# A change to a kernel

A Trainium2 kernel in raw Bass. Each change is traced through the code before it is run; then its result is given, and at the end why.

## The inputs

From the reference program:

~~~python
kernel_name = 'mk_audio_tower_d1_tok_audfeat2048_r4_898000'
~~~

The reference program's inputs, by name, type and shape:

~~~text
x: float32 [64, 750, 1]
L0_tok_W: float32 [512, 128]
L0_tok_b: float32 [512]
L0_attn_Wq: float32 [512, 2048]
L0_attn_bq: float32 [2048]
L0_attn_Wk: float32 [512, 2048]
L0_attn_bk: float32 [2048]
L0_attn_Wv: float32 [512, 2048]
L0_attn_bv: float32 [2048]
L0_attn_Wo: float32 [2048, 512]
L0_attn_bo: float32 [512]
L0_ffn_gate_w: float32 [2816, 512]
L0_ffn_down_w: float32 [512, 1408]
L0_ffn_gate_norm_w: float32 [512]
L0_ffn_down_norm_w: float32 [1408]
~~~

## The kernel

This version passes the check below. Parts that the changes do not touch are left out, as marked.

~~~python
from contextlib import ExitStack
import numpy as np
import concourse.bass as bass
from concourse import mybir
F32 = mybir.dt.float32
F32R = mybir.dt.float32r
BF16 = mybir.dt.bfloat16
ALU = mybir.AluOpType
ACT = mybir.ActivationFunctionType
AX = mybir.AxisListType
P = 128
B, SEQ = 64, 750
PATCH = 128
HOP = PATCH // 2
T = (SEQ - PATCH) // HOP + 1
N = B * T
NT = N // P
D = 512
KT = D // P
H = 16
DH = 128
PAIRS = H // 2
INTER = 1408
FT = INTER // P
EPS = 1e-5
SCALE = float(np.float32(1.0) / np.sqrt(np.float32(DH)))
MAGIC = 12582912.0
MASKED = -1.0e30
UNIT = 1024
GATE_UNITS = FT
DOWN_UNITS = (FT + 1) // 2
HALF_B = B // 2
GROUPS = (12, 10, 10)
GROUP_OFF = (0, 12, 22)
ROWS = tuple(T * g for g in GROUPS)
PACKED = (0, ROWS[0], ROWS[0] + ROWS[1])
R = ROWS[0]
HALF_N = T * HALF_B
TH = N // 2
STEP = ("s0", "s1", "fold_k", "s2", "s3", "fold_v", "t0", "t1", "turn", "t2", "t3", "bias_v",
        "o0", "o1", "k0", "o2", "o3", "k1", "k2", "k3", "v0", "v1", "v2", "w0", "w1", "w2")
BANK = {use: n % 3 for n, use in enumerate(STEP)}
QSTEP = ("turn_q", "fold_q", "q0", "q1", "q2", "q3")
QBANK = {use: n % 3 for n, use in enumerate(QSTEP)}
UNITS_FROM = 2
# ... lines 46 to 53 left out
def build(nc, x, tok_w, tok_b, wq, bq, wk, bk, wv, bv, wo, bo, gate_w, down_w, gate_g, down_g, mask, ident, out):
    with ExitStack() as ctx:
        def sb(name, shape, dt=F32):
            return ctx.enter_context(nc.sbuf_tensor(name, shape, dt))
        def sem(name):
            return ctx.enter_context(nc.semaphore(name))
        acc = ctx.enter_context(nc.psum_tensor("acc", [P, NT, D], F32))
        ring = ctx.enter_context(nc.psum_tensor("ring", [P, 3, 512], F32))
# ... lines 62 to 65 left out
        ones = sb("ones", [P, P])
        neg_half = sb("neg_half", [P, NT])
        bias_cols = sb("bias_cols", [P, 3 * H])
        pair_bias = sb("pair_bias", [P, 2, 2])
        tok_b_all = sb("tok_b_all", [P, D])
        res_b_all = sb("res_b_all", [P, D])
        centred = sb("centred", [P, KT, P + 2])
        stats = sb("stats", [P, NT, 6])
        moments = sb("moments", [P, NT, 2])
        var_eps = sb("var_eps", [P, NT])
        rstd = sb("rstd", [P, NT])
# ... lines 77 to 114 left out
        w_deq = sb("w_deq", [P, 2])
# ... lines 116 to 127 left out
        def in_queries(cols, dt=F32):
            words = cols if dt == F32 else cols // 2
            v = queries[:, taken[0]:taken[0] + words]
            taken[0] += words
            return v if dt == F32 else v.bitcast(dt)
        h2 = in_queries(NT * D).rearrange("p (t d) -> p t d", d=D)
        y_ln = in_queries(NT * D).rearrange("p (t d) -> p t d", d=D)
        result = y_ln
        q_in = in_queries(NT * D, BF16).rearrange("p (t d) -> p t d", d=D)
        q_in_t = in_queries(2 * D, BF16).rearrange("p (s d) -> p s d", d=D)
        sig = in_queries(2 * D).rearrange("p (s d) -> p s d", d=D)
        upper = gate_raw[:, :, :].rearrange("p u n -> p (u n)")[:, GATE_UNITS * UNIT // 2:]
        hid = upper[:, 0:2 * INTER].rearrange("p (s n) -> p s n", n=INTER)
        hid_q = upper[:, 2 * INTER:3 * INTER].bitcast(BF16).rearrange("p (s n) -> p s n", n=INTER)
        hid_t = upper[:, 3 * INTER:4 * INTER].bitcast(BF16).rearrange("p (s n) -> p s n", n=INTER)
        norms = wkv_sb[:, :, :, :].rearrange("p a k n -> p (a k n)")
        gate_g_all, down_g_all = norms[:, 0:D], norms[:, D:D + INTER]
        stats2 = sb("stats2", [P, NT, 6])
        moments2 = sb("moments2", [P, NT, 2])
        c_in = {n: sb(f"in_{n}", [P, NT]) for n in ("var", "rstd", "sq", "ms", "rms", "amax", "clip", "inv", "scale", "deq")}
        c_hid = {n: sb(f"hid_{n}", [P, NT]) for n in ("sq", "ms", "rms", "amax", "clip", "inv", "scale", "deq")}
        ld_x, ld_id, ld_tokw, ld_tokb, ld_mask, ld_bias, ld_rows = (sem(f"ld_{n}") for n in (
            "x", "id", "tokw", "tokb", "mask", "bias", "rows"))
        ld_wq = [sem(f"ld_wq{n}") for n in range(2)]
        ld_wk, ld_wv, ld_wo = (sem(f"ld_{n}") for n in ("wk", "wv", "wo"))
        ld_gate, ld_down, st_out = sem("ld_gate"), sem("ld_down"), sem("st_out")
        ring_clear, const_sb, neg_half_sb, row_sum_set, wdeq_sb, deq_sb = (
            sem(n) for n in ("ring_clear", "const_sb", "neg_half_sb", "row_sum_set", "wdeq_sb", "deq_sb"))
        w_turned, pt_turned, tok_mean, emb_ready, emb_opened, bias_turned, scaled_turned, rstd_spread, rstd_turned = (
            sem(n) for n in ("w_turned", "pt_turned", "tok_mean", "emb_ready", "emb_opened", "bias_turned", "scaled_turned",
                             "rstd_spread", "rstd_turned"))
        wt_emb_sb, pt_raw_sb, centred_sb, h_emb_sb, stats_sb, moments_sb, var_sb, rstd_sb = (
            sem(n) for n in ("wt_emb_sb", "pt_raw_sb", "centred_sb", "h_emb_sb", "stats_sb", "moments_sb",
                             "var_sb", "rstd_sb"))
        scaled_sb, diag_sb, pt_hi_sb, pt_lo_sb, rstd_all_sb, rstd_group_sb, bias_sb, id16_sb, mask_sb, resb_sb = (
            sem(n) for n in ("scaled_sb", "diag_sb", "pt_hi_sb", "pt_lo_sb", "rstd_all_sb", "rstd_group_sb",
                             "bias_sb", "id16_sb", "mask_sb", "resb_sb"))
        foldq_ready, foldq_sb, turnq_ready, aqhi_sb, aqlo_sb, q_ready, q_biased, q_sb = (sem(n) for n in (
            "foldq_ready", "foldq_sb", "turnq_ready", "aqhi_sb", "aqlo_sb", "q_ready", "q_biased", "q_sb"))
        s_ready, max_sb, exp_sb, inv_sb, probs_sb, t_ready, t_sb = (sem(n) for n in (
# ... lines 168 to 174 left out
        abs_sb, abs_two_sb, sums_ready, mean_sb, clip_sb, wscale_sb, scaled_w, tern_sb, wt_ready, wt_sb = (
            sem(n) for n in ("abs_sb", "abs_two_sb", "sums_ready", "mean_sb", "clip_sb", "wscale_sb",
                             "scaled_w", "tern_sb", "wt_ready", "wt_sb"))
        h2_sb, chain, in_var_sb, in_rstd_sb, y_sb, in_sq_sb, in_ms_sb, in_rms_sb, in_v_sb, q_in_sb = (
            sem(n) for n in ("h2_sb", "chain", "in_var_sb", "in_rstd_sb", "y_sb", "in_sq_sb", "in_ms_sb",
                             "in_rms_sb", "in_v_sb", "q_in_sb"))
        qt_ready, qt_sb, glu_ready, sig_sb, gated_sb, hid_sb, hid_sq_sb, hid_g_sb = (sem(n) for n in (
            "qt_ready", "qt_sb", "glu_ready", "sig_sb", "gated_sb", "hid_sb", "hid_sq_sb", "hid_g_sb"))
        hid_ms_sb, hid_rms_sb, hid_v_sb, hid_q_sb, ht_ready, ht_sb, down_ready, result_sb = (sem(n) for n in (
            "hid_ms_sb", "hid_rms_sb", "hid_v_sb", "hid_q_sb", "ht_ready", "ht_sb", "down_ready", "result_sb"))
        rstd_packed_sb, ptg_sb, ld_norms, acc_final = (sem(n) for n in ("rstd_packed_sb", "ptg_sb", "ld_norms", "acc_final"))
        def tb(ap, b0, nb):
            return ap.rearrange("p (t b) -> p t b", b=B)[:, :, b0:b0 + nb]
# ... lines 188 to 191 left out
        def chunk(i, n):
            return bass.ds(i * 2 * DH, 2 * DH) if not isinstance(i, int) else slice(i * 2 * DH, (i + 1) * 2 * DH)
# ... lines 194 to 199 left out
        def _(sp):
# ... lines 201 to 206 left out
            with nc.allow_non_contiguous_dma(reason="512 words of the embedding's bias, one per partition"):
                sp.dma_start(tok_wb[:, :, P:P + 1], tok_b.rearrange("(k p a) -> p k a", p=P, a=1)).then_inc(ld_tokw, 16)
            sp.dma_start(tok_b_all[:, :], tok_b.rearrange("(a d) -> a d", a=1).to_broadcast([P, D])).then_inc(ld_tokb, 16)
            wq_v = wq.rearrange("(k p) n -> p k n", p=P)
            wk_v = wk.rearrange("(k p) n -> p k n", p=P)
# ... lines 212 to 214 left out
                sp.dma_start(wq_sb[:, n, :, :], wq_v[:, :, chunk(n, 2)]).then_inc(ld_wq[n], 16)
            for n, bias in enumerate((bq, bk, bv)):
                sp.dma_start(bias_rows[n * H:(n + 1) * H, :], bias.rearrange("(h d) -> h d", d=DH)).then_inc(ld_bias, 16)
            sp.dma_start(mask32[:, :], mask).then_inc(ld_mask, 16)
            with sp.Fori(1, PAIRS // 2) as i:
                for n in range(2):
                    sp.wait_ge(foldq_ready, 2 * i + (n - 1))
                    sp.dma_start(wq_sb[:, n, :, :], wq_v[:, :, chunk(2 * i + n, 2)]).then_inc(ld_wq[n], 16)
            sp.dma_start(wk_sb[:, :, :], wk_v[:, :, chunk(0, 2)]).then_inc(ld_wk, 16)
            sp.dma_start(wv_sb[:, :, :], wv_v[:, :, chunk(0, 2)]).then_inc(ld_wv, 16)
            sp.dma_start(wo_sb[:, :, :], wo_v[:, 0:2, :]).then_inc(ld_wo, 16)
            sp.dma_start(res_b_all[:, :], bo.rearrange("(a d) -> a d", a=1).to_broadcast([P, D])).then_inc(ld_rows, 16)
            for u in range(0, GATE_UNITS):
                sp.dma_start(gate_raw[:, u, :].rearrange("p (r n) -> p r n", n=D),
                             gate_w.rearrange("(r u p) n -> p u r n", p=P, r=2)[:, u, :, :]).then_inc(ld_gate, 16)
# ... lines 230 to 252 left out
        def _(pe):
            read = {bank: (ring_clear, 1) for bank in range(3)}
            def take(bank, then_read):
                pe.wait_ge(*read[bank])
                read[bank] = then_read
                return ring[:, bank, :]
# ... lines 259 to 294 left out
            for t in range(NT):
                pe.matmul(acc[:, t, :], pt_raw[:, t * P:(t + 1) * P], w_t, start=True, stop=False)\
                    .then_inc(emb_opened, 1)
            pe.wait_ge(scaled_sb, NT)
            for bank, tiles in ((2, range(4)), (0, range(4, NT))):
                r = take(bank, (pt_lo_sb, 1 if bank == 2 else 2))
                for t in tiles:
                    m = pe.transpose(r[:, (t % 4) * P:(t % 4 + 1) * P], scaled[:, t, :], id32[:, :])
                m.then_inc(scaled_turned, 1)
            pe.wait_ge(diag_sb, NT)
            for bank, tiles in ((1, range(4)), (2, range(4, NT))):
                r = take(bank, (rstd_all_sb, bank))
# ... lines 307 to 441 left out
            def step(i, first=False, last=False):
                left = [] if first else [(h, t) for h in range(2) for t in range(NT)]
                def projections(k):
                    for _ in range(min(k, len(left))):
                        m = project(i - 1, *left.pop(0))
                        if not left:
                            m.then_inc(proj_done, 1)
                scores(i, 0)
                projections(1)
                scores(i, 1)
                projections(1)
                if not last:
                    fold_k(i + 1)
                scores(i, 2)
                projections(1)
                scores(i, 3)
                projections(1)
                if not last:
                    fold_v(i + 1)
                projections(1)
                turn_probs(i, 0)
                projections(1)
                turn_probs(i, 1)
                if not last:
                    turn_folds(i + 1)
                projections(1)
                turn_probs(i, 2)
                projections(1)
                turn_probs(i, 3)
                if not last:
                    spread_bias_v(i + 1)
                projections(2)
                weigh(i, 0)
                weigh(i, 1)
                if not last:
                    keys(i + 1, 0)
                weigh(i, 2)
                weigh(i, 3)
                if not last:
                    for n in range(1, 4):
                        keys(i + 1, n)
                    for n in range(3):
                        values(i + 1, n)
# ... lines 485 to 522 left out
            def turn_input(t):
                pe.wait_ge(q_in_sb, t + 1)
                take(0, (qt_sb, t + 1))
                for k in range(KT):
                    m = pe.transpose(ring16[:, 0, k * P:(k + 1) * P], q_in[:, t, k * P:(k + 1) * P], id16[:, :])
                m.then_inc(qt_ready, 1)
            def gate_up(t, c):
                n = 3 * t + c
                if n >= 2:
                    pe.wait_ge(hid_sb, n - 1)
                else:
                    pe.wait_ge(h2_sb, NT)
                if c == 0:
                    pe.wait_ge(qt_sb, t + 1)
                tiles = min(4, FT - 4 * c)
                for r in range(2):
                    dst = acc[:, 2 * (n % 2) + r, 0:tiles * P].rearrange("p (u n) -> p u n", n=P)
                    for k in range(KT):
                        m = pe.matmul(dst, q_in_t[:, t % 2, k * P:(k + 1) * P], gate_v[:, 4 * c:4 * c + tiles, k, r, :],
                                      start=(k == 0), stop=(k == KT - 1))
                    m.then_inc(glu_ready, 1)
            def turn_hidden(t):
                pe.wait_ge(hid_q_sb, t + 1)
                for bank, tiles in ((1, range(8)), (2, range(8, FT))):
                    take(bank, (ht_sb, 2 * t + bank))
                    for f in tiles:
                        m = pe.transpose(ring16[:, bank, f % 8 * P:(f % 8 + 1) * P],
                                         hid_q[:, t % 2, f * P:(f + 1) * P], id16[:, :])
                    m.then_inc(ht_ready, 1)
            def down(t):
                pe.wait_ge(ht_sb, 2 * t + 2)
                if t > 0:
                    pe.wait_ge(result_sb, t)
                for f in range(FT):
                    m = pe.matmul(acc[:, 4, :], hid_t[:, t % 2, f * P:(f + 1) * P], down_t[:, f * D:(f + 1) * D],
                                  start=(f == 0), stop=(f == FT - 1))
                m.then_inc(down_ready, 1)
            pe.wait_ge(wt_sb, turned + 2)
            turn_input(0)
            for t in range(NT):
                for c in range(3):
                    gate_up(t, c)
                if t + 1 < NT:
                    turn_input(t + 1)
                if t > 0:
                    turn_hidden(t - 1)
                    down(t - 1)
            turn_hidden(NT - 1)
            down(NT - 1)
        @block.scalar
        def _(act):
            def copy(dst, src, scale=1.0, bias=0.0):
                return act.activation(dst, src, ACT.Copy, scale=scale, bias=bias)
            for bank, cols in ((1, slice(0, 4 * P)), (2, slice(4 * P, N))):
                act.wait_ge(pt_turned, bank)
                copy(pt_raw[:, cols], ring[:, bank, 0:cols.stop - cols.start]).then_inc(pt_raw_sb, 1)
            act.wait_ge(bias_turned, 1)
            for n in range(3):
# ... lines 581 to 653 left out
            def step(i, last=False):
                exponentials(i, 0)
                exponentials(i, 1)
                if not last:
                    keep_fold(i + 1, 0)
                exponentials(i, 2)
                exponentials(i, 3)
                if not last:
                    keep_fold(i + 1, 1)
                keep_turned_probs(i, 0)
                keep_turned_probs(i, 1)
                if not last:
                    keep_turned(i + 1)
                keep_turned_probs(i, 2)
                keep_turned_probs(i, 3)
                if not last:
                    keep_bias_v(i + 1)
                keep_weighted(i, 0)
                keep_weighted(i, 1)
                if not last:
                    keep_keys(i + 1, 0)
                keep_weighted(i, 2)
                keep_weighted(i, 3)
                if not last:
                    for n in range(1, 4):
                        keep_keys(i + 1, n)
            def scale_gate(u):
                copy(gate_raw[:, span(u, 1), :], gate_raw[:, span(u, 1), :], scale=w_scale[:, 0:1], bias=MAGIC)\
                    .then_inc(scaled_w, 1)
            def scale_down(u, width=UNIT):
                unit = down_raw[:, span(u * UNIT, width)]
                copy(unit, unit, scale=w_scale[:, 1:2], bias=MAGIC).then_inc(scaled_w, 1)
# ... lines 686 to 703 left out
            scale_gate(GATE_UNITS - 1)
            scale_down(DOWN_UNITS - 1, UNIT // 2)
            step(PAIRS - 1, last=True)
            for t in range(NT):
                act.wait_ge(y_sb, t + 1)
                act.activation(q_in[:, t, :], y_ln[:, t, :], ACT.Square, accum_out=c_in["sq"][:, t:t + 1])\
                    .then_inc(in_sq_sb, 1)
            for t in range(NT):
                act.wait_ge(in_v_sb, t + 1)
                copy(q_in[:, t, :], y_ln[:, t, :], bias=-MAGIC).then_inc(q_in_sb, 1)
            def gates(t):
                for c in range(3):
                    n, w = 3 * t + c, min(4, FT - 4 * c) * P
                    act.wait_ge(glu_ready, 2 * n + 1)
                    if n >= 2:
                        act.wait_ge(gated_sb, n - 1)
                        act.wait_ge(hid_sb, n - 1)
                    act.activation(sig[:, n % 2, 0:w], acc[:, 2 * (n % 2), 0:w], ACT.Sigmoid,
                                   scale=c_in["deq"][:, t:t + 1]).then_inc(sig_sb, 1)
                act.wait_ge(hid_sb, 3 * t + 3)
                if t >= 2:
                    act.wait_ge(ht_ready, 2 * t - 2)
                act.activation(hid_q[:, t % 2, :], hid[:, t % 2, :], ACT.Square, accum_out=c_hid["sq"][:, t:t + 1])\
                    .then_inc(hid_sq_sb, 1)
            def round_hidden(t):
                act.wait_ge(hid_v_sb, t + 1)
                copy(hid_q[:, t % 2, :], hid[:, t % 2, :], bias=-MAGIC).then_inc(hid_q_sb, 1)
            act.wait_ge(deq_sb, 1)
            for t in range(NT):
                gates(t)
                if t > 0:
                    round_hidden(t - 1)
            round_hidden(NT - 1)
        @block.gpsimd
        def _(pool):
            pool.memset(ones[:, :], 1.0).then_inc(const_sb, 1)
            pool.memset(mean_w[:, :], 1.0 / D).then_inc(const_sb, 1)
            pool.memset(neg_half[:, :], -0.5).then_inc(neg_half_sb, 1)
            pool.wait_ge(neg_half_sb, 1)
            pool.wait_ge(var_sb, 1)
            pool.tensor_tensor(rstd[:, :], var_eps[:, :], neg_half[:, :], ALU.pow).then_inc(rstd_sb, 1)
            for part, (dst, src) in enumerate(((ptg_hi, pt_hi), (ptg_lo, pt_lo))):
                pool.wait_ge((pt_hi_sb, pt_lo_sb)[part], 2)
                for half in range(2):
                    for g, nb in enumerate(GROUPS):
                        pool.tensor_copy(dst[:, packed(half, g)].rearrange("p (t b) -> p t b", b=nb),
                                         tb(src[:, :], group_b0(half, g), nb)).then_inc(ptg_sb, 1)
            def take_queries(i):
                src = queries[:, span(i * 2 * N, 2 * N)].rearrange("p (h t b) -> p h t b", h=2, b=B)
                for half in range(2):
                    for g, nb in enumerate(GROUPS):
                        b0 = group_b0(half, g)
                        pool.tensor_copy(q_pair[:, :, packed(half, g)].rearrange("p h (t b) -> p h t b", b=nb),
                                         src[:, :, :, b0:b0 + nb]).then_inc(qpair_sb, 1)
            def take_biases(i):
                for n, col in enumerate((H + 2 * i + 2, 2 * H + 2 * i)):
                    pool.tensor_copy(pair_bias[:, n, :], bias_cols[:, span(col, 2)]).then_inc(pairb_sb, 1)
            def split_wo(i):
                pool.tensor_copy(wo_hi[:, :, :], wo_sb[:, :, :]).then_inc(wohi_sb, 1)
                pool.wait_ge(wohi_sb, i + 1)
                pool.tensor_tensor(wo_lo[:, :, :], wo_sb[:, :, :], wo_hi[:, :, :].bitcast(F32), ALU.subtract)\
                    .then_inc(wolo_sb, 1)
            pool.wait_ge(q_sb, 4 * PAIRS)
            take_queries(0)
            take_biases(0)
            pool.wait_ge(ld_wo, 16)
            split_wo(0)
            with pool.Fori(1, PAIRS) as i:
                pool.wait_ge(s_ready, 4 * i)
                take_queries(i)
                pool.wait_ge(proj_done, i)
                pool.wait_ge(ld_wo, 16 * i + 16)
                take_biases(i)
                split_wo(i)
            pool.wait_ge(in_var_sb, 1)
            pool.tensor_tensor(c_in["rstd"][:, :], c_in["var"][:, :], neg_half[:, :], ALU.pow).then_inc(in_rstd_sb, 1)
            pool.wait_ge(in_ms_sb, 1)
            pool.tensor_tensor(c_in["rms"][:, :], c_in["ms"][:, :], neg_half[:, :], ALU.pow).then_inc(in_rms_sb, 1)
            pool.wait_ge(ld_norms, 32)
            for t in range(NT):
                pool.wait_ge(hid_sq_sb, t + 1)
                pool.tensor_tensor(hid[:, t % 2, :], hid[:, t % 2, :], down_g_all, ALU.mult).then_inc(hid_g_sb, 1)
                pool.wait_ge(hid_ms_sb, t + 1)
                pool.tensor_tensor(c_hid["rms"][:, t:t + 1], c_hid["ms"][:, t:t + 1], neg_half[:, 0:1], ALU.pow)\
                    .then_inc(hid_rms_sb, 1)
        @block.vector
        def _(dve):
            done = [0]
            def linked(ins):
                done[0] += 1
                ins.then_inc(chain, 1)
                dve.wait_ge(chain, done[0])
            linked(dve.memset(tok_wb[:, :, P + 1:P + 2], 0.0))
            dve.memset(row_sum[:, :, :], 1.0).then_inc(row_sum_set, 1)
# ... lines 798 to 889 left out
            def step(i, last=False):
                maxima(i, 0)
                maxima(i, 1)
                normalise(i, 0)
                maxima(i, 2)
                normalise(i, 1)
                maxima(i, 3)
                normalise(i, 2)
                normalise(i, 3)
                if not last:
                    turned_rest(i + 1)
                weighted_rest(i, 0)
                weighted_rest(i, 1)
                if not last:
                    finish_keys(i + 1, 0)
                weighted_rest(i, 2)
                weighted_rest(i, 3)
                if not last:
                    for n in range(1, 4):
                        finish_keys(i + 1, n)
                    for n in range(3):
                        finish_values(i + 1, n)
# ... lines 912 to 920 left out
            def keep_turned_unit(n, dst, count, cols=UNIT):
                dve.wait_ge(wt_ready, count)
                dve.tensor_scalar(dst, ring16[:, BANK[f"w{n}"], 0:cols], -1.0, None, ALU.max).then_inc(wt_sb, 1)
# ... lines 924 to 935 left out
                finish_keys(0, n)
            for n in range(3):
                finish_values(0, n)
            dve.wait_ge(ld_rows, 16)
            dve.tensor_tensor(res_b_all[:, :], res_b_all[:, :], tok_b_all[:, :], ALU.add).then_inc(resb_sb, 1)
            dve.wait_ge(ld_gate, 16 * GATE_UNITS)
            dve.wait_ge(row_sum_set, 1)
            step(0)
            for n in range(4):
# ... lines 945 to 970 left out
            step(PAIRS - 1, last=True)
            keep_turned_unit(0, gate_t[:, (GATE_UNITS - 1) * UNIT:GATE_UNITS * UNIT], c + 1)
            keep_turned_unit(2, down_t[:, (DOWN_UNITS - 1) * UNIT:FT * D], c + 2, cols=UNIT // 2)
            dve.wait_ge(resb_sb, 1)
            for t in range(NT):
                dve.wait_ge(acc_final, t + 1)
                dve.tensor_tensor(h2[:, t, :], acc[:, t, :], res_b_all[:, :], ALU.add).then_inc(h2_sb, 1)
            for t in range(NT):
                dve.wait_ge(h2_sb, t + 1)
                linked(dve.bn_stats(stats2[:, t, :], h2[:, t, :]))
            for t in range(NT):
                linked(dve.bn_aggr(moments2[:, t, :], stats2[:, t, :]))
            dve.tensor_scalar(c_in["var"][:, :], moments2[:, :, 1], EPS, None, ALU.add).then_inc(in_var_sb, 1)
            dve.wait_ge(in_rstd_sb, 1)
            for t in range(NT):
                dve.tensor_scalar(y_ln[:, t, :], h2[:, t, :], moments2[:, t, 0:1], c_in["rstd"][:, t:t + 1],
                                  ALU.subtract, ALU.mult).then_inc(y_sb, 1)
            dve.wait_ge(in_sq_sb, NT)
            dve.tensor_scalar(c_in["ms"][:, :], c_in["sq"][:, :], 1.0 / D, EPS, ALU.mult, ALU.add).then_inc(in_ms_sb, 1)
            dve.wait_ge(in_rms_sb, 1)
            dve.wait_ge(ld_norms, 32)
            for t in range(NT):
                linked(dve.scalar_tensor_tensor(y_ln[:, t, :], y_ln[:, t, :], c_in["rms"][:, t:t + 1],
                                                gate_g_all, ALU.mult, ALU.mult))
            linked(dve.tensor_reduce(c_in["amax"][:, :], y_ln, AX.X, ALU.max, apply_absolute_value=True))
            linked(dve.tensor_scalar(c_in["clip"][:, :], c_in["amax"][:, :], 1e-5, None, ALU.max))
            linked(dve.reciprocal(c_in["inv"][:, :], c_in["clip"][:, :]))
            linked(dve.tensor_scalar(c_in["scale"][:, :], c_in["inv"][:, :], 127.0, None, ALU.mult))
            for t in range(NT):
                dve.tensor_scalar(y_ln[:, t, :], y_ln[:, t, :], c_in["scale"][:, t:t + 1], MAGIC, ALU.mult, ALU.add)\
                    .then_inc(in_v_sb, 1)
            dve.wait_ge(wdeq_sb, 1)
            dve.tensor_scalar(c_in["deq"][:, :], c_in["clip"][:, :], w_deq[:, 0:1], None, ALU.mult).then_inc(deq_sb, 1)
            def keep_input(t):
                dve.wait_ge(qt_ready, t + 1)
                dve.tensor_scalar(q_in_t[:, t % 2, :], ring16[:, 0, 0:D], 127.0, -128.0, ALU.min, ALU.max)\
                    .then_inc(qt_sb, 1)
            def gated(t):
                deq = c_in["deq"][:, t:t + 1]
                for c in range(3):
                    n, w = 3 * t + c, min(4, FT - 4 * c) * P
                    s = sig[:, n % 2, 0:w]
                    dve.wait_ge(sig_sb, n + 1)
                    dve.scalar_tensor_tensor(s, acc[:, 2 * (n % 2), 0:w], deq, s, ALU.mult, ALU.mult)\
                        .then_inc(gated_sb, 1)
                    dve.wait_ge(gated_sb, n + 1)
                    dve.wait_ge(glu_ready, 2 * n + 2)
                    if t >= 2 and c == 0:
                        dve.wait_ge(hid_q_sb, t - 1)
                    dve.scalar_tensor_tensor(hid[:, t % 2, 512 * c:512 * c + w], acc[:, 2 * (n % 2) + 1, 0:w], deq, s,
                                             ALU.mult, ALU.mult).then_inc(hid_sb, 1)
            def quantise_hidden(t):
                c = {k: v[:, t:t + 1] for k, v in c_hid.items()}
                h = hid[:, t % 2, :]
                dve.wait_ge(hid_sq_sb, t + 1)
                dve.tensor_scalar(c["ms"], c["sq"], 1.0 / INTER, EPS, ALU.mult, ALU.add).then_inc(hid_ms_sb, 1)
                dve.wait_ge(hid_g_sb, t + 1)
                linked(dve.tensor_reduce(c["amax"], h, AX.X, ALU.max, apply_absolute_value=True))
                dve.wait_ge(hid_rms_sb, t + 1)
                linked(dve.tensor_scalar(c["clip"], c["amax"], c["rms"], 1e-5, ALU.mult, ALU.max))
                linked(dve.reciprocal(c["inv"], c["clip"]))
                linked(dve.tensor_scalar(c["scale"], c["inv"], c["rms"], 127.0, ALU.mult, ALU.mult))
                dve.tensor_scalar(h, h, c["scale"], MAGIC, ALU.mult, ALU.add).then_inc(hid_v_sb, 1)
                linked(dve.tensor_scalar(c["deq"], c["clip"], w_deq[:, 1:2], None, ALU.mult))
            def keep_hidden(t):
                for bank, lo, hi in ((1, 0, 8 * P), (2, 8 * P, INTER)):
                    dve.wait_ge(ht_ready, 2 * t + bank)
                    if t >= 2:
                        dve.wait_ge(down_ready, t - 1)
                    dve.tensor_scalar(hid_t[:, t % 2, lo:hi], ring16[:, bank, 0:hi - lo], 127.0, -128.0,
                                      ALU.min, ALU.max).then_inc(ht_sb, 1)
            def finish(t):
                dve.wait_ge(down_ready, t + 1)
                dve.scalar_tensor_tensor(result[:, t, :], acc[:, 4, :], c_hid["deq"][:, t:t + 1], h2[:, t, :],
                                         ALU.mult, ALU.add).then_inc(result_sb, 1)
            keep_input(0)
            for t in range(NT):
                gated(t)
                if t + 1 < NT:
                    keep_input(t + 1)
                quantise_hidden(t)
                if t > 0:
                    keep_hidden(t - 1)
                    finish(t - 1)
            keep_hidden(NT - 1)
            finish(NT - 1)
INPUTS = ("x", "L0_tok_W", "L0_tok_b", "L0_attn_Wq", "L0_attn_bq", "L0_attn_Wk", "L0_attn_bk", "L0_attn_Wv",
          "L0_attn_bv", "L0_attn_Wo", "L0_attn_bo", "L0_ffn_gate_w", "L0_ffn_down_w", "L0_ffn_gate_norm_w",
          "L0_ffn_down_norm_w")
def kernel(**inputs):
# ... lines 1061 to 1066 left out
    args = [nc.dram_tensor(name, a.shape, mybir.dt.from_np(a.dtype), kind="ExternalInput").ap()
            for name, a in arrays.items()]
    out = nc.dram_tensor("out", (B, T, D), F32, kind="ExternalOutput").ap()
# ... lines 1070 to 1072 left out
~~~

## The check

Each version is built for the chip and then run in the instruction-level simulator with its race detector on. The run must end, and the outputs must be finite and agree with the reference within bounds. A version can fail by a data race, a semaphore race, a deadlock, NaN or inf, wrong values, a read of memory that it has not written, or a refusal by the build. The simulator fills memory that was never written with NaN and refuses most reads of bytes that still belong to an earlier tile.

## Change 1, to the kernel above

~~~diff
--- before.py
+++ after.py
@@ -68,7 +68,7 @@
         bias_cols = sb("bias_cols", [P, 3 * H])
         pair_bias = sb("pair_bias", [P, 2, 2])
         tok_b_all = sb("tok_b_all", [P, D])
-        res_b_all = sb("res_b_all", [P, D])
+        res_b = sb("res_b", [2, D])
         centred = sb("centred", [P, KT, P + 2])
         stats = sb("stats", [P, NT, 6])
         moments = sb("moments", [P, NT, 2])
@@ -135,33 +135,33 @@
         result = y_ln
         q_in = in_queries(NT * D, BF16).rearrange("p (t d) -> p t d", d=D)
         q_in_t = in_queries(2 * D, BF16).rearrange("p (s d) -> p s d", d=D)
-        sig = in_queries(2 * D).rearrange("p (s d) -> p s d", d=D)
+        silu = in_queries(2 * D).rearrange("p (s d) -> p s d", d=D)
+        hid_t = in_queries(2 * INTER, BF16).rearrange("p (s n) -> p s n", n=INTER)
         upper = gate_raw[:, :, :].rearrange("p u n -> p (u n)")[:, GATE_UNITS * UNIT // 2:]
-        hid = upper[:, 0:2 * INTER].rearrange("p (s n) -> p s n", n=INTER)
-        hid_q = upper[:, 2 * INTER:3 * INTER].bitcast(BF16).rearrange("p (s n) -> p s n", n=INTER)
-        hid_t = upper[:, 3 * INTER:4 * INTER].bitcast(BF16).rearrange("p (s n) -> p s n", n=INTER)
+        hid = upper[:, 0:3 * INTER].rearrange("p (s n) -> p s n", n=INTER)
+        hid_q = upper[:, 3 * INTER:4 * INTER].bitcast(BF16).rearrange("p (s n) -> p s n", n=INTER)
         norms = wkv_sb[:, :, :, :].rearrange("p a k n -> p (a k n)")
         gate_g_all, down_g_all = norms[:, 0:D], norms[:, D:D + INTER]
         stats2 = sb("stats2", [P, NT, 6])
         moments2 = sb("moments2", [P, NT, 2])
-        c_in = {n: sb(f"in_{n}", [P, NT]) for n in ("var", "rstd", "sq", "ms", "rms", "amax", "clip", "inv", "scale", "deq")}
-        c_hid = {n: sb(f"hid_{n}", [P, NT]) for n in ("sq", "ms", "rms", "amax", "clip", "inv", "scale", "deq")}
+        c_in = {n: sb(f"in_{n}", [P, NT]) for n in ("ms", "norm", "amax", "clip", "inv", "scale", "deq")}
+        c_hid = {n: sb(f"hid_{n}", [P, NT]) for n in ("sq", "ms", "norm", "amax", "clip", "inv", "scale", "deq")}
         ld_x, ld_id, ld_tokw, ld_tokb, ld_mask, ld_bias, ld_rows = (sem(f"ld_{n}") for n in (
             "x", "id", "tokw", "tokb", "mask", "bias", "rows"))
         ld_wq = [sem(f"ld_wq{n}") for n in range(2)]
         ld_wk, ld_wv, ld_wo = (sem(f"ld_{n}") for n in ("wk", "wv", "wo"))
         ld_gate, ld_down, st_out = sem("ld_gate"), sem("ld_down"), sem("st_out")
-        ring_clear, const_sb, neg_half_sb, row_sum_set, wdeq_sb, deq_sb = (
-            sem(n) for n in ("ring_clear", "const_sb", "neg_half_sb", "row_sum_set", "wdeq_sb", "deq_sb"))
+        ring_clear, const_sb, neg_half_sb, row_sum_set, wdeq_sb = (
+            sem(n) for n in ("ring_clear", "const_sb", "neg_half_sb", "row_sum_set", "wdeq_sb"))
         w_turned, pt_turned, tok_mean, emb_ready, emb_opened, bias_turned, scaled_turned, rstd_spread, rstd_turned = (
             sem(n) for n in ("w_turned", "pt_turned", "tok_mean", "emb_ready", "emb_opened", "bias_turned", "scaled_turned",
                              "rstd_spread", "rstd_turned"))
         wt_emb_sb, pt_raw_sb, centred_sb, h_emb_sb, stats_sb, moments_sb, var_sb, rstd_sb = (
             sem(n) for n in ("wt_emb_sb", "pt_raw_sb", "centred_sb", "h_emb_sb", "stats_sb", "moments_sb",
                              "var_sb", "rstd_sb"))
-        scaled_sb, diag_sb, pt_hi_sb, pt_lo_sb, rstd_all_sb, rstd_group_sb, bias_sb, id16_sb, mask_sb, resb_sb = (
+        scaled_sb, diag_sb, pt_hi_sb, pt_lo_sb, rstd_all_sb, rstd_group_sb, bias_sb, id16_sb, mask_sb = (
             sem(n) for n in ("scaled_sb", "diag_sb", "pt_hi_sb", "pt_lo_sb", "rstd_all_sb", "rstd_group_sb",
-                             "bias_sb", "id16_sb", "mask_sb", "resb_sb"))
+                             "bias_sb", "id16_sb", "mask_sb"))
         foldq_ready, foldq_sb, turnq_ready, aqhi_sb, aqlo_sb, q_ready, q_biased, q_sb = (sem(n) for n in (
             "foldq_ready", "foldq_sb", "turnq_ready", "aqhi_sb", "aqlo_sb", "q_ready", "q_biased", "q_sb"))
         s_ready, max_sb, exp_sb, inv_sb, probs_sb, t_ready, t_sb = (sem(n) for n in (
@@ -175,13 +175,13 @@
         abs_sb, abs_two_sb, sums_ready, mean_sb, clip_sb, wscale_sb, scaled_w, tern_sb, wt_ready, wt_sb = (
             sem(n) for n in ("abs_sb", "abs_two_sb", "sums_ready", "mean_sb", "clip_sb", "wscale_sb",
                              "scaled_w", "tern_sb", "wt_ready", "wt_sb"))
-        h2_sb, chain, in_var_sb, in_rstd_sb, y_sb, in_sq_sb, in_ms_sb, in_rms_sb, in_v_sb, q_in_sb = (
-            sem(n) for n in ("h2_sb", "chain", "in_var_sb", "in_rstd_sb", "y_sb", "in_sq_sb", "in_ms_sb",
-                             "in_rms_sb", "in_v_sb", "q_in_sb"))
-        qt_ready, qt_sb, glu_ready, sig_sb, gated_sb, hid_sb, hid_sq_sb, hid_g_sb = (sem(n) for n in (
-            "qt_ready", "qt_sb", "glu_ready", "sig_sb", "gated_sb", "hid_sb", "hid_sq_sb", "hid_g_sb"))
-        hid_ms_sb, hid_rms_sb, hid_v_sb, hid_q_sb, ht_ready, ht_sb, down_ready, result_sb = (sem(n) for n in (
-            "hid_ms_sb", "hid_rms_sb", "hid_v_sb", "hid_q_sb", "ht_ready", "ht_sb", "down_ready", "result_sb"))
+        h2_sb, chain, stats2_sb, in_ms_sb, in_norm_sb, in_scale_sb, in_v_sb, q_in_sb, in_deq_sb = (sem(n) for n in (
+            "h2_sb", "chain", "stats2_sb", "in_ms_sb", "in_norm_sb", "in_scale_sb", "in_v_sb", "q_in_sb", "in_deq_sb"))
+        qt_ready, qt_sb, glu_ready, silu_sb, hid_sb, hid_sq_sb, hid_g_sb = (sem(n) for n in (
+            "qt_ready", "qt_sb", "glu_ready", "silu_sb", "hid_sb", "hid_sq_sb", "hid_g_sb"))
+        hid_ms_sb, hid_norm_sb, hid_scale_sb, hid_v_sb, hid_q_sb, ht_ready, ht_sb, down_ready, result_sb = (
+            sem(n) for n in ("hid_ms_sb", "hid_norm_sb", "hid_scale_sb", "hid_v_sb", "hid_q_sb", "ht_ready",
+                             "ht_sb", "down_ready", "result_sb"))
         rstd_packed_sb, ptg_sb, ld_norms, acc_final = (sem(n) for n in ("rstd_packed_sb", "ptg_sb", "ld_norms", "acc_final"))
         def tb(ap, b0, nb):
             return ap.rearrange("p (t b) -> p t b", b=B)[:, :, b0:b0 + nb]
@@ -215,6 +215,8 @@
                 sp.dma_start(wq_sb[:, n, :, :], wq_v[:, :, chunk(n, 2)]).then_inc(ld_wq[n], 16)
             for n, bias in enumerate((bq, bk, bv)):
                 sp.dma_start(bias_rows[n * H:(n + 1) * H, :], bias.rearrange("(h d) -> h d", d=DH)).then_inc(ld_bias, 16)
+            for n, bias in enumerate((tok_b, bo)):
+                sp.dma_start(res_b[n:n + 1, :], bias.rearrange("(a d) -> a d", a=1)).then_inc(ld_rows, 16)
             sp.dma_start(mask32[:, :], mask).then_inc(ld_mask, 16)
             with sp.Fori(1, PAIRS // 2) as i:
                 for n in range(2):
@@ -223,7 +225,6 @@
             sp.dma_start(wk_sb[:, :, :], wk_v[:, :, chunk(0, 2)]).then_inc(ld_wk, 16)
             sp.dma_start(wv_sb[:, :, :], wv_v[:, :, chunk(0, 2)]).then_inc(ld_wv, 16)
             sp.dma_start(wo_sb[:, :, :], wo_v[:, 0:2, :]).then_inc(ld_wo, 16)
-            sp.dma_start(res_b_all[:, :], bo.rearrange("(a d) -> a d", a=1).to_broadcast([P, D])).then_inc(ld_rows, 16)
             for u in range(0, GATE_UNITS):
                 sp.dma_start(gate_raw[:, u, :].rearrange("p (r n) -> p r n", n=D),
                              gate_w.rearrange("(r u p) n -> p u r n", p=P, r=2)[:, u, :, :]).then_inc(ld_gate, 16)
@@ -295,6 +296,9 @@
             for t in range(NT):
                 pe.matmul(acc[:, t, :], pt_raw[:, t * P:(t + 1) * P], w_t, start=True, stop=False)\
                     .then_inc(emb_opened, 1)
+            pe.wait_ge(ld_rows, 32)
+            for t in range(NT):
+                pe.matmul(acc[:, t, :], ones[0:2, :], res_b[:, :], start=False, stop=False)
             pe.wait_ge(scaled_sb, NT)
             for bank, tiles in ((2, range(4)), (0, range(4, NT))):
                 r = take(bank, (pt_lo_sb, 1 if bank == 2 else 2))
@@ -531,7 +535,7 @@
                 if n >= 2:
                     pe.wait_ge(hid_sb, n - 1)
                 else:
-                    pe.wait_ge(h2_sb, NT)
+                    pe.wait_ge(h2_sb, 2 * n + 2)
                 if c == 0:
                     pe.wait_ge(qt_sb, t + 1)
                 tiles = min(4, FT - 4 * c)
@@ -553,6 +557,8 @@
                 pe.wait_ge(ht_sb, 2 * t + 2)
                 if t > 0:
                     pe.wait_ge(result_sb, t)
+                else:
+                    pe.wait_ge(h2_sb, NT)
                 for f in range(FT):
                     m = pe.matmul(acc[:, 4, :], hid_t[:, t % 2, f * P:(f + 1) * P], down_t[:, f * D:(f + 1) * D],
                                   start=(f == 0), stop=(f == FT - 1))
@@ -564,11 +570,12 @@
                     gate_up(t, c)
                 if t + 1 < NT:
                     turn_input(t + 1)
-                if t > 0:
-                    turn_hidden(t - 1)
-                    down(t - 1)
-            turn_hidden(NT - 1)
-            down(NT - 1)
+                if t > 1:
+                    turn_hidden(t - 2)
+                    down(t - 2)
+            for t in range(NT - 2, NT):
+                turn_hidden(t)
+                down(t)
         @block.scalar
         def _(act):
             def copy(dst, src, scale=1.0, bias=0.0):
@@ -704,36 +711,48 @@
             scale_gate(GATE_UNITS - 1)
             scale_down(DOWN_UNITS - 1, UNIT // 2)
             step(PAIRS - 1, last=True)
-            for t in range(NT):
-                act.wait_ge(y_sb, t + 1)
-                act.activation(q_in[:, t, :], y_ln[:, t, :], ACT.Square, accum_out=c_in["sq"][:, t:t + 1])\
-                    .then_inc(in_sq_sb, 1)
-            for t in range(NT):
-                act.wait_ge(in_v_sb, t + 1)
-                copy(q_in[:, t, :], y_ln[:, t, :], bias=-MAGIC).then_inc(q_in_sb, 1)
-            def gates(t):
-                for c in range(3):
-                    n, w = 3 * t + c, min(4, FT - 4 * c) * P
-                    act.wait_ge(glu_ready, 2 * n + 1)
-                    if n >= 2:
-                        act.wait_ge(gated_sb, n - 1)
-                        act.wait_ge(hid_sb, n - 1)
-                    act.activation(sig[:, n % 2, 0:w], acc[:, 2 * (n % 2), 0:w], ACT.Sigmoid,
-                                   scale=c_in["deq"][:, t:t + 1]).then_inc(sig_sb, 1)
+            def quantise(dst, values, scale, scaled_sem, rounded_sem, count):
+                copy(values, values, scale=scale, bias=MAGIC).then_inc(scaled_sem, 1)
+                act.wait_ge(scaled_sem, count)
+                copy(dst, values, bias=-MAGIC).then_inc(rounded_sem, 1)
+            def keep_residual(t):
+                act.wait_ge(acc_final, t + 1)
+                copy(h2[:, t, :], acc[:, t, :]).then_inc(h2_sb, 1)
+            def quantise_input(t):
+                act.wait_ge(in_scale_sb, t + 1)
+                quantise(q_in[:, t, :], y_ln[:, t, :], c_in["scale"][:, t:t + 1], in_v_sb, q_in_sb, t + 1)
+            def gates(t, c):
+                n, w = 3 * t + c, min(4, FT - 4 * c) * P
+                if c == 0:
+                    act.wait_ge(in_deq_sb, t + 1)
+                if n >= 2:
+                    act.wait_ge(hid_sb, n - 1)
+                act.wait_ge(glu_ready, 2 * n + 1)
+                act.activation(silu[:, n % 2, 0:w], acc[:, 2 * (n % 2), 0:w], ACT.Silu,
+                               scale=c_in["deq"][:, t:t + 1]).then_inc(silu_sb, 1)
+            def sum_squares(t):
                 act.wait_ge(hid_sb, 3 * t + 3)
                 if t >= 2:
                     act.wait_ge(ht_ready, 2 * t - 2)
-                act.activation(hid_q[:, t % 2, :], hid[:, t % 2, :], ACT.Square, accum_out=c_hid["sq"][:, t:t + 1])\
+                act.activation(hid_q[:, t % 2, :], hid[:, t % 3, :], ACT.Square, accum_out=c_hid["sq"][:, t:t + 1])\
                     .then_inc(hid_sq_sb, 1)
-            def round_hidden(t):
-                act.wait_ge(hid_v_sb, t + 1)
-                copy(hid_q[:, t % 2, :], hid[:, t % 2, :], bias=-MAGIC).then_inc(hid_q_sb, 1)
-            act.wait_ge(deq_sb, 1)
-            for t in range(NT):
-                gates(t)
+            def quantise_hidden(t):
+                act.wait_ge(hid_scale_sb, t + 1)
+                quantise(hid_q[:, t % 2, :], hid[:, t % 3, :], c_hid["scale"][:, t:t + 1], hid_v_sb, hid_q_sb, t + 1)
+            for t in range(NT):
+                keep_residual(t)
+                if t > 1:
+                    quantise_input(t - 2)
+            for t in range(NT):
+                gates(t, 0)
+                gates(t, 1)
                 if t > 0:
-                    round_hidden(t - 1)
-            round_hidden(NT - 1)
+                    quantise_hidden(t - 1)
+                gates(t, 2)
+                if t + 3 < NT:
+                    quantise_input(t + 3)
+                sum_squares(t)
+            quantise_hidden(NT - 1)
         @block.gpsimd
         def _(pool):
             pool.memset(ones[:, :], 1.0).then_inc(const_sb, 1)
@@ -775,17 +794,23 @@
                 pool.wait_ge(ld_wo, 16 * i + 16)
                 take_biases(i)
                 split_wo(i)
-            pool.wait_ge(in_var_sb, 1)
-            pool.tensor_tensor(c_in["rstd"][:, :], c_in["var"][:, :], neg_half[:, :], ALU.pow).then_inc(in_rstd_sb, 1)
-            pool.wait_ge(in_ms_sb, 1)
-            pool.tensor_tensor(c_in["rms"][:, :], c_in["ms"][:, :], neg_half[:, :], ALU.pow).then_inc(in_rms_sb, 1)
+            def inverse_norm(c, n, ms_sem, norm_sem):
+                pool.wait_ge(ms_sem, n + 1)
+                pool.tensor_tensor(c["norm"][:, n:n + 1], c["ms"][:, n:n + 1], neg_half[:, 0:1], ALU.pow)\
+                    .then_inc(norm_sem, 1)
+            def weigh_hidden(t):
+                pool.wait_ge(hid_sq_sb, t + 1)
+                pool.tensor_scalar(c_hid["ms"][:, t:t + 1], c_hid["sq"][:, t:t + 1], 1.0 / INTER, EPS,
+                                   ALU.mult, ALU.add).then_inc(hid_ms_sb, 1)
+                pool.tensor_tensor(hid[:, t % 3, :], hid[:, t % 3, :], down_g_all, ALU.mult).then_inc(hid_g_sb, 1)
+                inverse_norm(c_hid, t, hid_ms_sb, hid_norm_sb)
+            for t in range(3):
+                inverse_norm(c_in, t, in_ms_sb, in_norm_sb)
             pool.wait_ge(ld_norms, 32)
             for t in range(NT):
-                pool.wait_ge(hid_sq_sb, t + 1)
-                pool.tensor_tensor(hid[:, t % 2, :], hid[:, t % 2, :], down_g_all, ALU.mult).then_inc(hid_g_sb, 1)
-                pool.wait_ge(hid_ms_sb, t + 1)
-                pool.tensor_tensor(c_hid["rms"][:, t:t + 1], c_hid["ms"][:, t:t + 1], neg_half[:, 0:1], ALU.pow)\
-                    .then_inc(hid_rms_sb, 1)
+                if t + 3 < NT:
+                    inverse_norm(c_in, t + 3, in_ms_sb, in_norm_sb)
+                weigh_hidden(t)
         @block.vector
         def _(dve):
             done = [0]
@@ -936,8 +961,6 @@
                 finish_keys(0, n)
             for n in range(3):
                 finish_values(0, n)
-            dve.wait_ge(ld_rows, 16)
-            dve.tensor_tensor(res_b_all[:, :], res_b_all[:, :], tok_b_all[:, :], ALU.add).then_inc(resb_sb, 1)
             dve.wait_ge(ld_gate, 16 * GATE_UNITS)
             dve.wait_ge(row_sum_set, 1)
             step(0)
@@ -971,67 +994,45 @@
             step(PAIRS - 1, last=True)
             keep_turned_unit(0, gate_t[:, (GATE_UNITS - 1) * UNIT:GATE_UNITS * UNIT], c + 1)
             keep_turned_unit(2, down_t[:, (DOWN_UNITS - 1) * UNIT:FT * D], c + 2, cols=UNIT // 2)
-            dve.wait_ge(resb_sb, 1)
-            for t in range(NT):
-                dve.wait_ge(acc_final, t + 1)
-                dve.tensor_tensor(h2[:, t, :], acc[:, t, :], res_b_all[:, :], ALU.add).then_inc(h2_sb, 1)
-            for t in range(NT):
+            def input_stats(t):
                 dve.wait_ge(h2_sb, t + 1)
                 linked(dve.bn_stats(stats2[:, t, :], h2[:, t, :]))
-            for t in range(NT):
-                linked(dve.bn_aggr(moments2[:, t, :], stats2[:, t, :]))
-            dve.tensor_scalar(c_in["var"][:, :], moments2[:, :, 1], EPS, None, ALU.add).then_inc(in_var_sb, 1)
-            dve.wait_ge(in_rstd_sb, 1)
-            for t in range(NT):
-                dve.tensor_scalar(y_ln[:, t, :], h2[:, t, :], moments2[:, t, 0:1], c_in["rstd"][:, t:t + 1],
-                                  ALU.subtract, ALU.mult).then_inc(y_sb, 1)
-            dve.wait_ge(in_sq_sb, NT)
-            dve.tensor_scalar(c_in["ms"][:, :], c_in["sq"][:, :], 1.0 / D, EPS, ALU.mult, ALU.add).then_inc(in_ms_sb, 1)
-            dve.wait_ge(in_rms_sb, 1)
-            dve.wait_ge(ld_norms, 32)
-            for t in range(NT):
-                linked(dve.scalar_tensor_tensor(y_ln[:, t, :], y_ln[:, t, :], c_in["rms"][:, t:t + 1],
-                                                gate_g_all, ALU.mult, ALU.mult))
-            linked(dve.tensor_reduce(c_in["amax"][:, :], y_ln, AX.X, ALU.max, apply_absolute_value=True))
-            linked(dve.tensor_scalar(c_in["clip"][:, :], c_in["amax"][:, :], 1e-5, None, ALU.max))
-            linked(dve.reciprocal(c_in["inv"][:, :], c_in["clip"][:, :]))
-            linked(dve.tensor_scalar(c_in["scale"][:, :], c_in["inv"][:, :], 127.0, None, ALU.mult))
-            for t in range(NT):
-                dve.tensor_scalar(y_ln[:, t, :], y_ln[:, t, :], c_in["scale"][:, t:t + 1], MAGIC, ALU.mult, ALU.add)\
-                    .then_inc(in_v_sb, 1)
-            dve.wait_ge(wdeq_sb, 1)
-            dve.tensor_scalar(c_in["deq"][:, :], c_in["clip"][:, :], w_deq[:, 0:1], None, ALU.mult).then_inc(deq_sb, 1)
+                dve.bn_aggr(moments2[:, t, :], stats2[:, t, :]).then_inc(stats2_sb, 1)
+                dve.wait_ge(stats2_sb, t + 1)
+                dve.tensor_scalar(c_in["ms"][:, t:t + 1], moments2[:, t, 1:2], 1.0 + EPS, EPS * EPS,
+                                  ALU.mult, ALU.add).then_inc(in_ms_sb, 1)
+            def scales(c, t, w, scale_sem, norm_sem):
+                col = {k: v[:, t:t + 1] for k, v in c.items()}
+                dve.wait_ge(norm_sem, t + 1)
+                linked(dve.tensor_scalar(col["clip"], col["amax"], col["norm"], 1e-5, ALU.mult, ALU.max))
+                linked(dve.reciprocal(col["inv"], col["clip"]))
+                dve.tensor_scalar(col["scale"], col["inv"], col["norm"], 127.0, ALU.mult, ALU.mult)\
+                    .then_inc(scale_sem, 1)
+                return dve.tensor_scalar(col["deq"], col["clip"], w_deq[:, w:w + 1], None, ALU.mult)
+            def input_scale(t):
+                linked(dve.scalar_tensor_tensor(y_ln[:, t, :], h2[:, t, :], moments2[:, t, 0:1], gate_g_all,
+                                                ALU.subtract, ALU.mult))
+                linked(dve.tensor_reduce(c_in["amax"][:, t:t + 1], y_ln[:, t, :], AX.X, ALU.max,
+                                         apply_absolute_value=True))
+                scales(c_in, t, 0, in_scale_sb, in_norm_sb).then_inc(in_deq_sb, 1)
             def keep_input(t):
                 dve.wait_ge(qt_ready, t + 1)
                 dve.tensor_scalar(q_in_t[:, t % 2, :], ring16[:, 0, 0:D], 127.0, -128.0, ALU.min, ALU.max)\
                     .then_inc(qt_sb, 1)
-            def gated(t):
-                deq = c_in["deq"][:, t:t + 1]
-                for c in range(3):
-                    n, w = 3 * t + c, min(4, FT - 4 * c) * P
-                    s = sig[:, n % 2, 0:w]
-                    dve.wait_ge(sig_sb, n + 1)
-                    dve.scalar_tensor_tensor(s, acc[:, 2 * (n % 2), 0:w], deq, s, ALU.mult, ALU.mult)\
-                        .then_inc(gated_sb, 1)
-                    dve.wait_ge(gated_sb, n + 1)
-                    dve.wait_ge(glu_ready, 2 * n + 2)
-                    if t >= 2 and c == 0:
-                        dve.wait_ge(hid_q_sb, t - 1)
-                    dve.scalar_tensor_tensor(hid[:, t % 2, 512 * c:512 * c + w], acc[:, 2 * (n % 2) + 1, 0:w], deq, s,
-                                             ALU.mult, ALU.mult).then_inc(hid_sb, 1)
-            def quantise_hidden(t):
-                c = {k: v[:, t:t + 1] for k, v in c_hid.items()}
-                h = hid[:, t % 2, :]
-                dve.wait_ge(hid_sq_sb, t + 1)
-                dve.tensor_scalar(c["ms"], c["sq"], 1.0 / INTER, EPS, ALU.mult, ALU.add).then_inc(hid_ms_sb, 1)
+            def gated(t, c):
+                n, w = 3 * t + c, min(4, FT - 4 * c) * P
+                dve.wait_ge(silu_sb, n + 1)
+                dve.wait_ge(glu_ready, 2 * n + 2)
+                if t >= 3 and c == 0:
+                    dve.wait_ge(hid_q_sb, t - 2)
+                dve.scalar_tensor_tensor(hid[:, t % 3, 512 * c:512 * c + w], acc[:, 2 * (n % 2) + 1, 0:w],
+                                         c_in["deq"][:, t:t + 1], silu[:, n % 2, 0:w], ALU.mult, ALU.mult)\
+                    .then_inc(hid_sb, 1)
+            def hidden_scale(t):
                 dve.wait_ge(hid_g_sb, t + 1)
-                linked(dve.tensor_reduce(c["amax"], h, AX.X, ALU.max, apply_absolute_value=True))
-                dve.wait_ge(hid_rms_sb, t + 1)
-                linked(dve.tensor_scalar(c["clip"], c["amax"], c["rms"], 1e-5, ALU.mult, ALU.max))
-                linked(dve.reciprocal(c["inv"], c["clip"]))
-                linked(dve.tensor_scalar(c["scale"], c["inv"], c["rms"], 127.0, ALU.mult, ALU.mult))
-                dve.tensor_scalar(h, h, c["scale"], MAGIC, ALU.mult, ALU.add).then_inc(hid_v_sb, 1)
-                linked(dve.tensor_scalar(c["deq"], c["clip"], w_deq[:, 1:2], None, ALU.mult))
+                linked(dve.tensor_reduce(c_hid["amax"][:, t:t + 1], hid[:, t % 3, :], AX.X, ALU.max,
+                                         apply_absolute_value=True))
+                linked(scales(c_hid, t, 1, hid_scale_sb, hid_norm_sb))
             def keep_hidden(t):
                 for bank, lo, hi in ((1, 0, 8 * P), (2, 8 * P, INTER)):
                     dve.wait_ge(ht_ready, 2 * t + bank)
@@ -1043,15 +1044,33 @@
                 dve.wait_ge(down_ready, t + 1)
                 dve.scalar_tensor_tensor(result[:, t, :], acc[:, 4, :], c_hid["deq"][:, t:t + 1], h2[:, t, :],
                                          ALU.mult, ALU.add).then_inc(result_sb, 1)
+            dve.wait_ge(wdeq_sb, 1)
+            dve.wait_ge(ld_norms, 32)
+            input_stats(0)
+            input_stats(1)
+            input_scale(0)
+            input_stats(2)
+            input_scale(1)
+            input_stats(3)
+            input_stats(4)
             keep_input(0)
-            for t in range(NT):
-                gated(t)
+            input_scale(2)
+            for t in range(NT):
+                gated(t, 0)
+                if t + 3 < NT:
+                    input_scale(t + 3)
+                gated(t, 1)
+                if t > 0:
+                    hidden_scale(t - 1)
+                gated(t, 2)
                 if t + 1 < NT:
                     keep_input(t + 1)
-                quantise_hidden(t)
-                if t > 0:
-                    keep_hidden(t - 1)
-                    finish(t - 1)
+                if t > 1:
+                    keep_hidden(t - 2)
+                    finish(t - 2)
+            keep_hidden(NT - 2)
+            hidden_scale(NT - 1)
+            finish(NT - 2)
             keep_hidden(NT - 1)
             finish(NT - 1)
 INPUTS = ("x", "L0_tok_W", "L0_tok_b", "L0_attn_Wq", "L0_attn_bq", "L0_attn_Wk", "L0_attn_bk", "L0_attn_Wv",
~~~

### Trace

1. Hunks in order (N = 640, NT = 5, FT = 11).
- `res_b_all` [P, D] becomes `res_b` [2, D].
- `sig` becomes `silu`; `hid_t` moves into `queries`; `hid` gets 3 slots, `hid_q` moves to words 3·INTER to 4·INTER of `upper`; `c_in` loses `var`, `rstd` and `sq`, and `rms` becomes `norm` in `c_in` and `c_hid`.
- Semaphores: `deq_sb`, `resb_sb`, `gated_sb` and others go; `stats2_sb`, `in_norm_sb`, `in_scale_sb`, `in_deq_sb`, `silu_sb`, `hid_norm_sb`, `hid_scale_sb` come.
- SP: two DMAs into `res_b` on `ld_rows`; broadcast DMA removed.
- PE: bias matmul into `acc` banks 0 to 4; `gate_up` waits `h2_sb` 2n+2; `down(0)` waits `h2_sb` NT; lag becomes 2.
- ACT: copies `acc` to `h2`, quantises, uses Silu.
- Pool: per-tile `ms` and pow.
- DVE: per-tile stats and scales, new order.

2. Space. `queries` is read at `span(i * 2 * N, 2 * N)` for 8 pairs: 10240 words. Taken: 2560 + 2560 + 1280 + 512 + 1024 + 1408 = 9344, which fits. `upper` holds 11·1024 − 5632 = 5632 words = 4·INTER, exactly used.

3. Bias matmul. `ones[0:2, :]` and `res_b[:, :]` are fp32, K = 2, both from partition 0, 512 columns: one bank. `pe.wait_ge(ld_rows, 32)` needs both DMAs in full. It accumulates after the `start=True` matmul on the same bank; the Trainium skill, PSUM, states that matmuls start and complete in program order. `ones` comes from the Pool memset on `const_sb`; the PE wait on it, and any reader behind `emb_opened`, lie in left-out lines and are not judged. The sum tok_b + bo equals the removed add.

4. Arithmetic. Old: y = (h − mean)·rstd, mean square = var/(var+EPS), then rms. Product rstd·rms = (var + EPS·(var+EPS))^−0.5 = (var·(1+EPS) + EPS²)^−0.5, the new `norm`. `clip` = max(amax·norm, 1e-5), `scale` = inv·norm·127 on the unnormalised `y_ln`: same value. Silu(deq·g)·deq·up equals the old two products. The values agree.

5. Does the start deadlock? ACT: residual 0, 1, 2, quantise 0, residual 3, quantise 1, residual 4, quantise 2. DVE: stats 0, 1, scale 0, stats 2, scale 1, stats 3 (needs `h2_sb` 4, after quantise 0, which needs scale 0: done), stats 4 (needs quantise 1, scale 1: done), `keep_input(0)` (PE needs `q_in_sb` 1), scale 2. Pool norms 0 to 2, then 3 and 4 need `in_ms_sb` 4, 5, issued earlier.

6. Loop. t = 0: `gated(0,0)`, `input_scale(3)` needs `in_norm_sb` 4, which Pool gives before `weigh_hidden(0)`. ACT `quantise_input(3)` follows, `sum_squares(0)` needs `hid_sb` 3. t = 1: `input_scale(4)` needs norm 4, after `weigh_hidden(0)`: available. `hidden_scale(0)` precedes `gated(1,2)` on DVE and `quantise_hidden(0)` precedes `gates(1,2)` on ACT; `hid_g_sb` 1 depends on `sum_squares(0)` and on Pool's earlier waits, met by then. t = 2: PE does `turn_hidden(0)` after `turn_input(3)`; ACT `sum_squares(2)` needs `ht_ready` 2, met. Tail: `keep_hidden(3)` needs `hid_q_sb` 4, from `hidden_scale(3)` at t = 4; then `hidden_scale(4)`, `finish(3)`, `keep_hidden(4)`. No cycle appears.

7. PSUM banks. n = 0 writes banks 0, 1 after `h2_sb` 2; n = 1 writes banks 2, 3 after 4; bank 4 after 5. Reuse at n ≥ 2 waits `hid_sb` n−1, which follows `silu_sb` n−1, so the ACT read of the gate bank is finished too. ACT reads the even bank, DVE the odd one, so the readers do not collide.

8. Is `hid_q` slot t % 2 free when `sum_squares(t)` writes its scratch output? It waits `ht_ready` 2t−2: for t = 2, both transposes of tile 0; for t = 4, value 6, tile 2. The previous writer `quantise_hidden(t−2)` precedes those transposes. `quantise_hidden(t)` rewrites the slot after `hid_scale_sb` t+1, reached through `hid_sq_sb`, Pool and `hid_g_sb`. Slot 1 holds tile 1 from `quantise_hidden(1)` until `sum_squares(3)` waits `ht_ready` 4. Ordered.

9. `hid` slots. `gated(3,0)` writes slot 0 after `hid_q_sb` 1, the last read of tile 0; `gated(4,0)` waits 2. Later chunks follow that wait. ACT's in-place scaling follows DVE's reduce through `linked` and `hid_scale_sb`; its second copy waits `scaled_sem`. Pool's in-place multiply follows `hid_sq_sb`. Its preceding `tensor_scalar` touches other tensors, and the pow waits `hid_ms_sb`.

10. DVE same-engine reads. The Trainium skill, VectorE, warns that a same-engine read after write needs a semaphore. `moments2` is covered by `stats2_sb`; `clip`, `inv`, `amax`, `y_ln` by `linked`. Is `c_in["deq"][t]` covered when `gated(t, c)` reads it? ACT waits `in_deq_sb` t+1 at c = 0, and DVE waits `silu_sb` n+1, so it is. `c_hid["deq"]` is `linked`. `h2[t]` in `input_scale` was waited for in `input_stats(t)`.

11. `result` aliases `y_ln`. `finish(t)` writes after `down_ready` t+1, which descends from `q_in_sb` t+1, the end of ACT's read of `y_ln[t]`. `q_in_t` slot t % 2: `keep_input(t+1)` waits `qt_ready` t+2, raised by transposes issued after `gate_up(t−1)`, in PE order. `hid_t` reuse waits `down_ready` t−1.

12. Are the `queries` bytes free when ACT now writes `h2`? Earlier readers are Pool's `take_queries`, last i = 7. ACT waits `acc_final` t+1, the same count DVE waited, raised by PE after the last projections, which need the scores of pair 7 and hence `qpair_sb`; those lines are left out. `hid_t`, words 7936 to 9344, is written after `ht_ready`, later still. Ring bank 0: `turn_input(0)` uses `take`, and DVE's `keep_turned_unit` stays ahead of the new lines.

13. A sharper question on `keep_residual`: does ACT read bank t while PE still writes it? `acc_final` t+1 is per tile and each tile is its own bank, as the shape [P, NT, 512] fp32 gives. Closed by that wait.

14. Operands. `ACT.Silu` is in the function list of the Trainium skill, ScalarE. `copy` with a column as `scale` and an immediate bias has the form of `scale_gate`, a [128,1] fp32 SBUF scale. Pool's `tensor_scalar` and pow touch only SBUF. Each new semaphore has one incrementing engine in a fixed order, and `ld_rows` is waited at its full 32. `chain` stays paired: `linked(scales(...))` increments after the inner links, and the returned instruction carries one increment in both uses. Rounding by scale·x + MAGIC on ACT may differ only at ties.

15. Weighing. No fault is certain on the printed lines. The riskiest new access is ACT's scratch write into `hid_q` under the lag of 2, closed by `act.wait_ge(ht_ready, 2 * t - 2)`. Residual risks are the unseen ordering of `ones` and `emb_opened`, and acceptance of Silu. The forecast is a pass.

Verdict before the run: it passes the check (chance of passing: 77 in 100).

### Result

The version passed the check.

## Why change 1 passed

A near version failed with a data race:

~~~text
PsumBankConflict: PSUM bank conflict (core 0): Activation READ(acc) and the earlier DVE READ(acc) both use PSUM bank 0, partitions 0-31, and nothing orders them: the earlier instruction is DVE instruction #409 and engine Activation is only synchronized with DVE instructions through #406.
Prior Instruction I-3155 : DVE BNStats wait:S[acc_final]>=1 out=[dt.float32@stats2_set:[[30, 128], [1, 6]]] in=[dt.float32@acc_set:[[2560, 128], [1, 512]]]  update:S[chain]++1
Current Instruction I-2279 : ACT Activation wait:S[acc_final]>=1 out=[dt.float32@queries_set:[[10240, 128], [1, 512]]] in=[dt.float32@acc_set:[[2560, 128], [1, 512]], 0, 1, 0] func=ActivationFunctionType.Copy  update:S[h2_sb]++1
~~~

From that version to this one:

~~~diff
--- before.py
+++ after.py
@@ -537,5 +537,4 @@
                 else:
                     pe.wait_ge(h2_sb, 2 * n + 2)
-                    pe.wait_ge(stats2_sb, 2 * n + 2)
                 if c == 0:
                     pe.wait_ge(qt_sb, t + 1)
@@ -561,5 +560,4 @@
                 else:
                     pe.wait_ge(h2_sb, NT)
-                    pe.wait_ge(stats2_sb, NT)
                 for f in range(FT):
                     m = pe.matmul(acc[:, 4, :], hid_t[:, t % 2, f * P:(f + 1) * P], down_t[:, f * D:(f + 1) * D],
@@ -998,6 +996,6 @@
             keep_turned_unit(2, down_t[:, (DOWN_UNITS - 1) * UNIT:FT * D], c + 2, cols=UNIT // 2)
             def input_stats(t):
-                dve.wait_ge(acc_final, t + 1)
-                linked(dve.bn_stats(stats2[:, t, :], acc[:, t, :]))
+                dve.wait_ge(h2_sb, t + 1)
+                linked(dve.bn_stats(stats2[:, t, :], h2[:, t, :]))
                 dve.bn_aggr(moments2[:, t, :], stats2[:, t, :]).then_inc(stats2_sb, 1)
                 dve.wait_ge(stats2_sb, t + 1)
@@ -1013,5 +1011,4 @@
                 return dve.tensor_scalar(col["deq"], col["clip"], w_deq[:, w:w + 1], None, ALU.mult)
             def input_scale(t):
-                dve.wait_ge(h2_sb, t + 1)
                 linked(dve.scalar_tensor_tensor(y_ln[:, t, :], h2[:, t, :], moments2[:, t, 0:1], gate_g_all,
                                                 ALU.subtract, ALU.mult))
~~~

In this version ACT is the only engine that reads `acc` banks 0 to 4 when the residual is taken out: `keep_residual` does `copy(h2[:, t, :], acc[:, t, :]).then_inc(h2_sb, 1)` after `acc_final` t+1. The easiest place to break it was `input_stats`, and two lines keep it right: `dve.wait_ge(h2_sb, t + 1)` and `dve.bn_stats(stats2[:, t, :], h2[:, t, :])`, which take the statistics from the SBUF copy.

The near version had `dve.wait_ge(acc_final, t + 1)` and `bn_stats` on `acc[:, t, :]`. DVE and ACT were then released by the same count and read the same bank with nothing between them. The message names the pair: I-3155 (BNStats) and I-2279 (Copy), both waiting on `acc_final` >= 1, bank 0, partitions 0-31.

The rule comes from the Trainium skill, PSUM, and the message agrees with it: two engines on one bank and quadrant at once raise a collision error, read against read included, and colliding readers mostly get wrong data. In the original kernel DVE's `tensor_tensor` into `h2` was the single reader at that point. With one reader, `h2_sb` alone frees the banks: 2 for banks 0 and 1, 4 for banks 2 and 3, 5 for bank 4. The pass is a simulator result; a chip run is not run.

The trace in hindsight. The forecast was right. Steps 7 and 13 carried it: PE's waits on `h2_sb` 2, 4 and 5, and `acc_final` t+1 ahead of ACT's copy. The trace never asked whether DVE reads bank t beside that copy; step 10 only noted that `input_stats(t)` waits for `h2[t]`. Step 15 ranked the `hid_q` scratch write as riskiest, whereas the near version failed on the shared bank. Steps 3 (`ones`, `emb_opened`) and 12 (`acc_final`, `qpair_sb`) rested on left-out lines, and step 11 leaned on PE program order to free `q_in_t`. The pass settles these, the acceptance of Silu and the rounding at ties for the simulator's check, not for the chip.

To carry over. When a change moves a PSUM evacuation to another engine, list every engine that reads that bank and check that a semaphore orders them, reads against reads included; two engines waiting on the same producer count are not ordered with each other.
